# A change to a kernel

A Trainium2 kernel in raw Bass. Each change is traced through the code before it is run; then its result is given, and at the end why.

## The inputs

The reference program's inputs, by name, type and shape:

~~~text
x: float32 [32, 64, 1024]
itok_B_0_23: int32 [32]
itok_B_0_7: int32 [32]
L0_cond_W: float32 [1024, 1024]
L0_cond_b: float32 [1024]
L0_cond_lora_As: float32 [32, 1024, 16]
L0_cond_lora_Bs: float32 [32, 16, 1024]
L0_attn_wq: float32 [1024, 4096]
L0_attn_wk: float32 [1024, 1024]
L0_attn_wv: float32 [1024, 1024]
L0_attn_wo: float32 [4096, 1024]
L0_cond2_W: float32 [1024, 1024]
L0_cond2_Wr: float32 [8, 1024]
L0_cond2_A: float32 [8, 16, 1024]
L0_cond2_B: float32 [8, 1024, 16]
L0_ffn_base_w: float32 [1024, 1024]
L0_ffn_base_b: float32 [1024]
L0_ffn_A: float32 [64, 1024]
L0_ffn_B: float32 [16, 1024, 64]
L0_ffn_router_w: float32 [16, 1024]
~~~

## The kernel

This version passes the check below. Parts that the changes do not touch are left out, as marked.

~~~python
from contextlib import ExitStack
import numpy as np
import concourse.bass as bass
from concourse import mybir
F32 = mybir.dt.float32
F32R = mybir.dt.float32r
I32 = mybir.dt.int32
U32 = mybir.dt.uint32
ALU = mybir.AluOpType
ACT = mybir.ActivationFunctionType
AX = mybir.AxisListType
P = 128
D = 1024
KC = D // P
SEQ = 64
BATCH = 32
HALVES = 2
TOK = BATCH * SEQ // HALVES
NT = 512
TT = TOK // NT
TB = TOK // P
BPT = NT // P
HD = 128
NKV = 8
GQ = 4
# ... lines 26 to 35 left out
KB = 1024
# ... lines 37 to 53 left out
OB_ROWS = 1024
OKB = NKV * GQ * HD // OB_ROWS
T_W1 = 0
T_WO = len(W1_ORDER)
T_AR = T_WO + OKB * KC
# ... lines 59 to 68 left out
M_AF, M_AR = RF + EF, RF + EF + E2
# ... lines 70 to 73 left out
Q_3 = Q_WO + OKB * KC * TT
# ... lines 75 to 91 left out
def build(nc, x, ids1, ids2, b1, A1, B1, wq, wk, wv, wo, W2, B2, Wf, bf, arf, wr2, tw, consts,
          gates_d, m_d, c2_d, o_d, ws_d, out):
    assert D == TOK and KC == TB
    with ExitStack() as ctx:
        BASE = (nc.sbuf_base + 31) // 32 * 32
        at = [198 * KB]
        def sb(name, shape, dt=F32, offset=None):
            size = 4 * int(np.prod(shape[1:]))
# ... lines 100 to 106 left out
        CBH = {b: sb(f"{b}_hi", [P, 4 * NT], F32R, offset=16 * i * KB) for i, b in enumerate(places)}
        CBL = {b: sb(f"{b}_lo", [P, 4 * NT], F32R, offset=(16 * i + 8) * KB) for i, b in enumerate(places)}
        XTH = [sb(f"xt_hi{t}", [P, KC * NT], F32R, offset=o * KB) for t, o in enumerate((16, 112))]
        XTL = [sb(f"xt_lo{t}", [P, KC * NT], F32R, offset=o * KB) for t, o in enumerate((48, 128))]
        XTR = [sb(f"xt_raw{t}", [P, KC * NT], offset=o * KB) for t, o in enumerate((48, 128))]
        AH = sb("lora_a_hi", [P, TT * D], F32R, offset=64 * KB)
        AL = sb("lora_a_lo", [P, TT * D], F32R, offset=72 * KB)
# ... lines 114 to 123 left out
        VX = [sb(f"v_rows{t}", [P, NT], offset=(116 + 2 * t) * KB) for t in range(TT)]
        Q = [[sb(f"q_rot{r}{t}", [P, NT], offset=(122 + 4 * r + 2 * t) * KB) for t in range(TT)] for r in range(2)]
        K = sb("k_rot", [P, TOK], offset=130 * KB)
        VV = sb("v_tok", [P, TB * HD], offset=134 * KB)
        SM = [sb(f"probs{i}", [P, NT], offset=(142 + 4 * i) * KB) for i in range(2)]
        PT = [sb(f"probs_t{t}", [P, 2 * NT], offset=(148 + 4 * t) * KB) for t in range(TT)]
        OS_ = sb("o_out", [P, 2 * NT], offset=156 * KB)
        OH = [sb(f"o_hi{s}", [P, KC * TOK], F32R, offset=o * KB) for s, o in enumerate((0, 112))]
# ... lines 132 to 140 left out
        RAW = [sb(f"raw{i}", [P, D], offset=(160 + 4 * i) * KB) for i in range(2)]
        WH = [sb(f"w_hi{i}", [P, D], F32R, offset=(168 + 4 * i) * KB) for i in range(2)]
        WL = [sb(f"w_lo{i}", [P, D], F32R, offset=(176 + 4 * i) * KB) for i in range(2)]
        RAWP = sb("raw_pair", [P, 2 * D], offset=160 * KB)
        s_at = (168, 176, 172, 180, 184, 188, 192)
        SH = [sb(f"s_hi{i}", [P, NT], F32R, offset=s_at[i] * KB) for i in range(7)]
        SL = [sb(f"s_lo{i}", [P, NT], F32R, offset=(s_at[i] + 2) * KB) for i in range(7)]
# ... lines 148 to 172 left out
        GA = sb("gate_a", [P, TB * EF])
# ... lines 174 to 183 left out
        PJ = [ctx.enter_context(nc.psum_tensor(f"prod{i}", [P, NT], F32)) for i in range(4)]
        QB = PJ[2:] + PJ[:2]
        TP = [ctx.enter_context(nc.psum_tensor(f"turned{i}", [P, D], F32)) for i in range(2)]
        SCB, TBK = TP[0][:, 0:NT], TP[0][:, NT:2 * NT]
        OB = [TP[1][:, r * NT:(r + 1) * NT] for r in range(2)]
        def sem(name):
            return ctx.enter_context(nc.semaphore(name))
# ... lines 191 to 221 left out
        prod = sem("prod")
# ... lines 223 to 225 left out
        cb_sum = sem("cb_sum")
# ... lines 227 to 233 left out
        ws_out = sem("w_sums_out")
# ... lines 235 to 253 left out
        l_hi = sem("lora_hi")
        l_lo = sem("lora_lo")
# ... lines 256 to 283 left out
        def o_lows(s, tensors=None):
            return (OLP if tensors is None else tensors)[2 * s:2 * s + 2]
# ... lines 286 to 291 left out
        def raw_count(hf, i):
            loaded = [n for h in range(hf + 1) for n in range(i + 1 if h == hf else T_N)
                      if n != T_AR and n % 2 == i % 2]
            return 16 * len(loaded)
        def pair_no(hf, g, qd):
            return (hf * NKV + g) * QUADS + qd
        def q_done(n, i):
            return n * 7 + i + 1
        def quad_at(n, k):
            return n * 7 + k + 1
        def pair_count(n, h):
            gg, qd = divmod(n, QUADS)
            if h == 0 and gg >= NKV:
                return 16 * (4 * NKV + 3 * (gg - NKV) + 1 + qd)
            return 16 * (4 * gg + 2 + qd)
        def rotated_at(gg, qd, i):
            return 10 * gg + (0, 2, 6)[qd] + i + 1
        def qbase(hf):
            return hf * Q_N
# ... lines 311 to 319 stand in the diff
            return (i + 1) % 2
        def v_cols(t, m):
            return VX[t][:, m * 2 * P:(m + 1) * 2 * P].rearrange("p (s b k) -> p b s k", s=2, b=2)
        def o_lo_at(hf, kb, i):
            return (hf * OKB + kb) * 16 - 4 * (2 * hf + min(kb, 2)) + i + 1
        def o_parts(kb, m):
            if kb + 1 == OKB:
                return range(0)
            if kb == 0:
                return range((0, 4, 7, 10, 13)[m - 11], (4, 7, 10, 13, 16)[m - 11]) if m >= 11 else range(0)
            return range(2 * (m - 8), 2 * (m - 7)) if m >= 8 else range(0)
        def wo_q(kb, j, t):
            if kb == 0 and j < 2:
                return Q_WO + 2 * t + j
            return Q_WO + (kb * KC + j) * TT + t
        def wo_order(kb):
            jt = [(j, t) for j in range(KC) for t in range(TT)]
            return [(0, 0), (1, 0), (0, 1), (1, 1)] + jt[4:] if kb == 0 else jt
        @block.sync
        def _(sp):
# ... lines 340 to 377 left out
            def load_tile(hf, i, src):
                sp.dma_start(RAW[i % 2][:] if i < T_WO or i >= T_AR else view(RAW[i % 2][:], KC), src
                             ).then_inc(raw_in[i % 2], 16)
            for i in range(2, KC + 3):
# ... lines 382 to 391 left out
                elif i == KC:
# ... lines 393 to 395 left out
            def load_w1(hf, n):
                if n >= 2:
                    sp.wait_ge(w_lo, pool_no(hf, n - 2) + 1)
                elif hf:
# ... lines 400 to 406 left out
            def load_pair(n, hf, g, qd):
                dst = RAWP[:].rearrange("p (k m) -> p k m", k=KC)
                for h in range(2):
                    ks = slice(4 * h, 4 * h + 4)
                    if g == 0 and qd == 0:
                        sp.wait_ge(w_lo, pool_no(hf, T_WO - 2 + h) + 1)
                    elif h == 0 and hf == 0:
                        sp.wait_ge(s_sum, 4 * (n - 1) + 4)
                    elif h == 0:
                        sp.wait_ge(s_lo, 7 * (n - 1) + 1)
                    else:
                        sp.wait_ge(s_lo, 7 * (n - 1) + 6)
                    wide = 2 if hf == 0 or h == 1 else 1
                    if qd == QD_KV:
                        for s, w in enumerate((wk, wv)[:wide]):
                            sp.dma_start(dst[:, ks, s * P:(s + 1) * P],
                                         w.rearrange("(k p) n -> p k n", p=P)[:, ks, g * P:(g + 1) * P]
                                         ).then_inc(pair_in[h], 16)
                    else:
                        c = (g * GQ + 2 * (qd - 1)) * HD
# ... lines 427 to 433 stand in the diff
            def store_sums(n):
                sp.wait_ge(s_sum, 4 * n + 4)
                for k in range(4):
                    sp.dma_start(ws_d[n, k], WT[k][:]).then_inc(ws_out, 16)
            def load_sums(n, first):
                m = n - NKV * QUADS
                if first:
                    sp.wait_ge(ws_out, 64 * NKV * QUADS)
                for k, count in ((1, 3), (0, 4), (3, 5), (2, 7)):
                    if not first:
                        sp.wait_ge(s_lo, 7 * (n - 1) + count)
                    elif k == 1:
                        sp.wait_ge(cb_lo, C_N + C_AT["t1", 0])
                    elif k == 3:
                        sp.wait_ge(prod, qbase(1) + Q_WO)
                    sp.dma_start(WT[k][:], ws_d[m, k]).then_inc(ws_in[k], 16)
            def load_wo(hf, n):
                if n < 2:
                    sp.wait_ge(s_lo, 7 * (pair_no(hf, NKV - 1, QD_23)) + 7)
                else:
                    sp.wait_ge(w_lo, pool_no(hf, T_WO + n - 2) + 1)
                kb, j = n // KC, n % KC
                load_tile(hf, T_WO + n, wo.rearrange("(k p) n -> p k n", p=P)[:, kb * KC:(kb + 1) * KC,
                                                                              j * P:(j + 1) * P])
            def load_o(hf, kb):
# ... lines 459 to 461 left out
                elif kb == 1:
                    sp.wait_ge(o_stored, 16 * 4 * (hf + 1) * NKV)
                    sp.wait_ge(qprod, q_done(pair_no(hf, NKV - 1, QD_23), 6))
                else:
                    sp.wait_ge(prod, qbase(hf) + wo_q(kb - 2, KC - 1, TT - 1) + 1)
                for c in range(KC):
                    sp.dma_start(chunk_of(o_lows(kb % 2, OWP), c), o_d[kb * KC + c]).then_inc(o_in[c], 16)
# ... lines 469 to 472 left out
            for hf in range(HALVES):
                q_base = qbase(hf)
                sp.wait_ge(fold_prod, 3 * (KC + 1))
                if hf:
                    sp.wait_ge(prod, q_base)
# ... lines 478 to 481 left out
                load_b1(hf, 0, slice(0, D))
                for n in range(3, T_WO):
                    load_w1(hf, n)
                    if n == 6:
                        sp.wait_ge(prod, q_base + QN["c3.0"] + 1)
                        load_b1(hf, 1, slice(0, NT))
                    if n == 10:
                        sp.wait_ge(prod, q_base + QN["c7.0"] + 1)
                        load_b1(hf, 1, slice(NT, D))
                for g in range(NKV):
                    for qd in range(QUADS):
                        load_pair(pair_no(hf, g, qd), hf, g, qd)
                if hf == 0:
                    store_sums(NKV * QUADS - 1)
                load_wo(hf, 0)
                load_wo(hf, 1)
                load_o(hf, 0)
                load_x1(hf)
# ... lines 500 to 506 stand in the diff
                m_all_out(sp)
                def load_m(j):
                    if j == 0:
                        sp.wait_ge(w_lo, pool_no(hf, T_AR - 2) + 1)
                    else:
                        sp.wait_ge(w_lo_d, dve_no(hf, T_M + j - 2) + 1)
                    load_tile(hf, T_M + j, m_d[j])
                for j in range(4):
                    load_m(j)
                sp.wait_ge(taken, q_base + (Q3["gt1"] + 1 + 4))
                sp.dma_start(gates_d[0:E2, :], GT[0:E2, :]).then_inc(gates_out, 16)
                sp.wait_ge(gates_out, hf * 32 + 16)
                for e in range(E2):
                    sp.dma_start(GT[e * R2:(e + 1) * R2, :], gates_d[e:e + 1, :].to_broadcast([R2, TOK])
                                 ).then_inc(gates_in, 16)
                for j in range(4, 7):
                    load_m(j)
                sp.wait_ge(taken, q_base + (Q3["gf1"] + 1 + 4))
# ... lines 525 to 531 left out
                for s in range(KC):
                    sp.wait_ge(w_lo_d, dve_no(hf, T_B + s - 2) + 1)
                    load_tile(hf, T_B + s, tw[TW_B + s])
                    sp.wait_ge(prod, q_base + (Q_O + TT * (s - 2) + TT))
# ... lines 536 to 546 left out
        def _(pe):
            pe.wait_ge(ident_in, 16)
            def three(dst, wh, wl, xh, xl, start, stop):
                pe.matmul(dst, wh, xh, start=start, stop=False)
                pe.matmul(dst, wh, xl, start=False, stop=False)
                return pe.matmul(dst, wl, xh, start=False, stop=stop)
            def main(q, s, xh, xl, start=True, stop=True, m=P, chunk=lambda k: None):
                for k in range(KC):
                    chunk(k)
                    ws = slice(k * P, k * P + m)
                    mm = three(PJ[q % 4][0:m, :], WH[s][:, ws], WL[s][:, ws], xh(k), xl(k),
                               start and k == 0, stop and k == KC - 1)
                return mm
            def flat(tensor, t):
                return lambda k: tensor[:, k * TOK + t * NT:k * TOK + (t + 1) * NT]
            def parts(tensors, t):
                return lambda k: chunk_of(tensors, k, t)
# ... lines 564 to 569 left out
            for i in range(KC + 1):
                fold_bank(3 * i)
                pe.wait_ge(fold_in[fold_buf(i)], 16 * (i // 2 + 1))
                for k in range(KC):
                    mm = pe.matmul(PJ[3 * i % 4][:, 0:M_AF], RAW[fold_buf(i)][:, k * P:(k + 1) * P],
                                   ES[:, k * M_AF:(k + 1) * M_AF], start=(k == 0), stop=(k == KC - 1))
                mm.then_inc(fold_prod, 1)
                pe.wait_ge(fold_w, i + 1)
                hold(pe)
                for t in range(D // NT):
# ... lines 580 to 583 left out
                    main(3 * i + 1 + t, fold_buf(i), flat(XH, t), parts(XLP, t), chunk=chunk).then_inc(fold_prod, 1)
            for hf in range(HALVES):
                q_base = qbase(hf)
                def tile_ready(i):
                    if i < T_POOL:
                        pe.wait_ge(w_lo, pool_no(hf, i) + 1)
                    else:
                        pe.wait_ge(w_lo_d, dve_no(hf, i) + 1)
                    hold(pe)
                def bank_free(q):
                    if q_base + q >= 4:
                        pe.wait_ge(taken, q_base + q + 1)
                def c_main(n, chunk=lambda k: None):
                    j, t = W1_ORDER[n]
                    q = QN[f"c{j}.{t}"]
                    tile_ready(T_W1 + n)
                    bank_free(q)
                    mm = main(q, n % 2, tiled(XTH[t]), tiled(XTL[t]), stop=False, chunk=chunk)
                    if n < 2:
                        mm.then_inc(first_used, 1)
                def c_lora(n):
                    j, t = W1_ORDER[n]
                    pe.wait_ge(l_lo, lora_no(hf, n))
                    hold(pe)
                    three(PJ[QN[f"c{j}.{t}"] % 4][:], B1H[n % 3][:], B1L[:, j * P:(j + 1) * P], HMH[:],
                          HML[:, t * NT:(t + 1) * NT], False, True).then_inc(prod, 1)
                def h_lora(t):
                    q = QN[f"h{t}"]
                    bank_free(q)
                    for k in range(KC):
                        ws = slice(t * D + k * P, t * D + (k + 1) * P)
                        mm = three(PJ[q % 4][:], AH[:, ws], AL[:, ws], tiled(XTH[t])(k), tiled(XTL[t])(k),
                                   k == 0, k == KC - 1)
                    mm.then_inc(prod, 1)
                pe.wait_ge(xt_lo, xt_no(hf, 0, KC - 1))
                pe.wait_ge(fold_taken, 3 * (KC + 1) - 1)
                hold(pe)
                c_main(0)
                pe.wait_ge(fold_taken, 3 * (KC + 1))
                c_main(1)
                pe.wait_ge(a_lo, hf + 1)
                hold(pe)
                h_lora(0)
                c_main(2)
                for n in range(3):
                    c_lora(n)
                for n in range(3, T_WO):
# ... lines 631 to 636 left out
                def product(n, i, first):
# ... lines 638 to 641 left out
                    if i < 4 and first:
                        pe.wait_ge(taken, q_base + Q_WO - 4 + i + 1 + 4)
                    elif i == 0:
                        pe.wait_ge(quad_in, quad_at(n - 1, A_U3))
                    elif i in (1, 2) and not first and pq == QD_KV:
                        pe.wait_ge(quad_in, quad_at(n - 1, (A_C22, A_C21)[i - 1]))
                    elif i in (1, 2, 3) and not first:
                        pe.wait_ge(rs_in, rotated_at(pg, pq, 1 if pq == QD_KV else i))
                    elif i == 4:
                        pe.wait_ge(p1_in, n + 1)
                    elif i == 5:
                        pe.wait_ge(rs_in, rotated_at(gg, qd, 0))
                    elif i == 6:
                        pe.wait_ge(quad_in, quad_at(n, A_U2))
                    hold(pe)
                    for k in range(4):
                        if first:
                            pe.wait_ge(cb_lo, hf * C_N + C_AT[name, k])
                        ws, xs = slice(k * P, (k + 1) * P), slice(k * NT, (k + 1) * NT)
                        mm = three(QB[bank][:], SH[i][:, ws], SL[i][:, ws], CBH[name][:, xs], CBL[name][:, xs],
                                   k == 0, k == 3)
                    mm.then_inc(qprod, 1)
                def score(gg, p, t):
# ... lines 665 to 671 left out
                    for b in range(BPT):
                        for r in range(2):
                            for s in range(2):
                                c = b * P + s * SEQ
                                o = (b // 2) * 2 * P + r * P + (b % 2) * SEQ
                                mm = pe.matmul(SCB[s * SEQ:(s + 1) * SEQ, o:o + SEQ],
                                               Q[r][t][:, c:c + SEQ], K[:, t * NT + c:t * NT + c + SEQ],
                                               start=True, stop=True)
                    mm.then_inc(scores, 1)
                def turn_p(gg, p, t):
# ... lines 682 to 688 left out
                    for b in range(BPT):
                        mm = pe.transpose(TBK[:, b * P:(b + 1) * P], SM[v % 2][:, b * P:(b + 1) * P], ident)
                    mm.then_inc(p_turned, 1)
                def turn_v(gg):
# ... lines 693 to 697 left out
                    for t in range(TT):
                        for m in range(2):
                            for s in range(2):
                                o = t * NT + (2 * m + s) * P
                                mm = pe.transpose(TP[0][:, o:o + P], VX[t][:, o - t * NT:o - t * NT + P], ident)
                    mm.then_inc(v_turned, 1)
                def pv(gg, t, hb):
# ... lines 705 to 711 left out
                    for s in range(2):
                        for b in range(2):
                            rows = slice(b * SEQ, (b + 1) * SEQ)
                            vv = t * NT + (2 * hb + s) * HD
                            mm = pe.matmul(view(OB[b], GQ, s * SEQ, (s + 1) * SEQ), VV[rows, vv:vv + HD],
                                           pt[rows, hb, s], start=True, stop=True)
                    mm.then_inc(pv_done, 1)
# ... lines 719 to 741 left out
                                    pv(gg - 1, 1, 0)
                                if at_ == (QD_01, 6):
                                    pv(gg - 1, 1, 1)
                            if at_ == (QD_01, 5):
                                turn_v(gg)
                            if at_ == (QD_23, 1):
                                score(gg, 0, 0)
                            if at_ == (QD_23, 3):
                                score(gg, 0, 1)
                            if at_ == (QD_23, 6):
                                turn_p(gg, 0, 0)
                tile_ready(T_WO)
                tile_ready(T_WO + 1)
                for t in range(TT):
                    for j in range(2):
                        q = wo_q(0, j, t)
                        bank_free(q)
                        if q == Q_WO:
# ... lines 760 to 776 stand in the diff
                    else:
                        score(last_gg, 1, 1)
                        turn_p(last_gg, 1, 0)
                for kb in range(OKB):
                    s = kb % 2
                    for j in range(2 if kb == 0 else 0, KC):
                        tile_ready(T_WO + kb * KC + j)
                        for t in range(TT):
                            q = wo_q(kb, j, t)
                            bank_free(q)
                            def o_chunk(k):
                                if j == 0 and kb == 1 and t == 1 and k >= 4:
                                    pe.wait_ge(o_lo_d, 8 * hf + k + 1)
                                elif j == 0:
                                    pe.wait_ge(o_lo, o_lo_at(hf, kb, t * KC + k))
                            main(q, j % 2, flat(OH[s], t), parts(o_lows(s), t), chunk=o_chunk).then_inc(prod, 1)
                            if kb == 0:
                                m = 2 * j + t
                                if m == 4:
# ... lines 796 to 807 left out
                def small(t):
                    q = Q3[f"ar{t}"]
                    bank_free(q)
                    main(q, 0, flat(CH, t), flat(CL, t), m=M_AR, chunk=x1_chunk(t)).then_inc(prod, 1)
                def h2(t):
                    q = Q3[f"h{t}"]
                    bank_free(q)
                    main(q, 1, flat(CH, t), flat(CL, t)).then_inc(prod, 1)
                def by_token(name, source, m):
                    for t in range(TT):
# ... lines 818 to 821 left out
                        for b in range(BPT):
                            mm = pe.transpose(PJ[q % 4][:, b * m:(b + 1) * m],
                                              AF32[0:m, t * NT + b * P:t * NT + (b + 1) * P], ident[0:m, 0:m])
                        mm.then_inc(prod, 1)
                def gates_by_expert(name, e):
                    for t in range(TT):
                        q = Q3[f"{name}{t}"]
                        bank_free(q)
                        for b in range(BPT):
                            c = (t * BPT + b) * e
                            mm = pe.transpose(PJ[q % 4][0:e, b * P:(b + 1) * P], GA[:, c:c + e], ident)
                        mm.then_inc(prod, 1)
                def m_block(j, t):
# ... lines 835 to 838 left out
                    main(q, j % 2, flat(CH, t), flat(CL, t)).then_inc(prod, 1)
# ... lines 840 to 856 left out
                for t in range(TT):
                    q = Q3[f"bh{t}"]
                    bank_free(q)
                    pe.matmul(PJ[q % 4][0:M_AF, :], BA32[:], H2[:, t * NT:(t + 1) * NT], start=True, stop=True
                              ).then_inc(prod, 1)
# ... lines 862 to 871 left out
                for s in range(KC):
                    tile_ready(T_B + s)
                    for t in range(TT):
# ... lines 875 to 879 left out
                        main(q, s % 2, flat(XH, t), parts(XLP, t), stop=False, chunk=g_chunk)
# ... lines 881 to 883 left out
                        ts = slice(t * NT, (t + 1) * NT)
                        three(PJ[q % 4][:], BCH[s % 2][:], BCL[s % 2][:], H2H[:, ts], H2L[:, ts], False, True
                              ).then_inc(prod, 1)
        @block.scalar
        def _(act):
# ... lines 889 to 892 left out
            def w2_hi(i):
# ... lines 894 to 896 left out
                act.copy(WH[fold_buf(i)][:], RAW[fold_buf(i)][:]).then_inc(fold_hi, 1)
# ... lines 898 to 903 left out
            def x_hi(hf, t, k):
                act.wait_ge(x_in[t][k], 16 * (hf + 1))
                xs = slice(k * NT, (k + 1) * NT)
                act.copy(XTH[t][:, xs], XTR[t][:, xs]).then_inc(xt_hi, 1)
            def tile_hi(hf, i, free=None):
                act.wait_ge(raw_in[i % 2], raw_count(hf, i))
                if free is not None:
                    act.wait_ge(prod, qbase(hf) + free + 1)
                act.copy(WH[i % 2][:], RAW[i % 2][:]).then_inc(w_hi, 1)
# ... lines 913 to 931 left out
            for hf in range(HALVES):
                q_base = qbase(hf)
                def is_prod(q):
                    act.wait_ge(prod, q_base + q + 1)
                act.wait_ge(a_in, 16 * TT * SPT * (hf + 1))
                if hf:
                    act.wait_ge(prod, qbase(hf))
# ... lines 939 to 941 left out
                def c_hi(j):
                    is_prod(QN[f"c{j}.0"])
                    dst = CBH["b11" if j < 4 else "b21"][:, (j % 4) * NT:(j % 4 + 1) * NT]
                    act.activation(dst, PJ[QN[f"c{j}.0"] % 4][:], ACT.Identity, bias=B1C[:, j:j + 1]
# ... lines 946 to 949 left out
                    for k in range(4 * n, 4 * n + 4):
                        x_hi(hf, 1, k)
                def hm_high(t):
                    act.wait_ge(taken, q_base + QN[f"h{t}"] + 1 + 4)
                    if t:
                        act.wait_ge(prod, q_base + QN["c7.0"] + 1)
                    act.copy(HMH[:], HM[:, t * NT:(t + 1) * NT]).then_inc(l_hi, 1)
                def b1_high(n):
                    j, t = W1_ORDER[n]
                    act.wait_ge(b1_in, 16 * SPT * (3 * hf + 1 + (0 if t == 0 else 1 + (j >= 4))))
                    if n >= 3:
                        pj, pt = W1_ORDER[n - 3]
                        act.wait_ge(prod, q_base + QN[f"c{pj}.{pt}"] + 1)
                    elif hf:
                        act.wait_ge(gates_in_sb, 2 * hf)
                    act.copy(B1H[n % 3][:], B1S[:, j * P:(j + 1) * P]).then_inc(l_hi, 1)
                hm_high(0)
                b1_high(0)
# ... lines 968 to 980 stand in the diff
                    if i < 2:
                        act.wait_ge(pair_in[i], pair_count(n, i))
                    if g0:
                        act.wait_ge(prod, q_base + Q_WO - (1 if i < 2 else 0))
                        if i == 6:
                            act.wait_ge(cb_lo, hf * C_N + C_AT["t2", 3])
                    else:
                        act.wait_ge(qprod, q_done(n - 1, i))
                    src = {0: raw3[:, 0:4, 0:P], 1: raw3[:, 4:8, 0:P], 2: view(WT[1][:], 4), 4: view(WT[0][:], 4),
                           3: view(WT[3][:], 4), 5: raw3[:, 4:8, P:2 * P], 6: view(WT[2][:], 4)}[i]
                    sums = {2: 2, 4: 1, 3: 3 if g0 else 4, 6: 4 if g0 else 3}
                    if i in sums and hf == 0:
                        act.wait_ge(s_sum, 4 * n + sums[i])
                    elif i in sums:
                        k = {2: 1, 4: 0, 3: 3, 6: 2}[i]
                        act.wait_ge(ws_in[k], 16 * (n - NKV * QUADS + 1))
                    act.copy(view(SH[i][:], 4), src).then_inc(s_hi, 1)
                for j in range(4):
# ... lines 999 to 1005 stand in the diff
                    q = QN[f"c{j + 4}.1"]
                    is_prod(q)
                    xs = slice(j * NT, (j + 1) * NT)
                    act.activation(CBH["b22"][:, xs], PJ[q % 4][:], ACT.Identity, bias=B1C[:, j + 4:j + 5]
                                   ).then_inc(cb_hi, 1)
                    if j == 3:
                        s_high(pair_no(hf, 0, 0), 2)
# ... lines 1013 to 1019 stand in the diff
                def p1_copy(n):
                    act.wait_ge(qprod, q_done(n, PR_1))
                    if n:
                        act.wait_ge(quad_in, quad_at(n - 1, A_C12))
                    act.copy(X0[:], QB[(7 * n + PR_1) % 4][:]).then_inc(p1_in, 1)
                def exps(v):
                    act.wait_ge(nmax_in, v + 1)
                    for c in range(8):
                        r = (v % 2) * 8 + c
                        ss = SM[v % 2][:, c * SEQ:(c + 1) * SEQ]
                        ins = act.activation(ss, ss, ACT.Exp, bias=NMX[:, r:r + 1], scale=SM_SCALE,
                                             accum_out=SUM[:, r:r + 1])
                    ins.then_inc(exp_in, 1)
                def p_out(v):
                    gg, p, t = v // 4, v // 2 % 2, v % 2
                    act.wait_ge(p_turned, v + 1)
                    if gg:
                        act.wait_ge(pv_done, 4 * (gg - 1) + 2 * t + 2)
# ... lines 1038 to 1058 left out
                def o_high(kb, i):
                    t, c = i // KC, i % KC
                    act.wait_ge(o_in[c], 16 * (hf * OKB + kb + 1))
# ... lines 1062 to 1064 left out
                    act.copy(OH[s][:, c * TOK + t * NT:c * TOK + (t + 1) * NT], chunk_of(o_lows(s, OWP), c, t)
# ... lines 1066 to 1069 left out
                for g in range(NKV):
                    gg = hf * NKV + g
                    for qd in range(QUADS):
                        n = pair_no(hf, g, qd)
                        more = not (g == NKV - 1 and qd == QD_23)
                        for i in range(7):
# ... lines 1076 to 1081 left out
                            elif more and i != 3:
# ... lines 1083 to 1110 left out
                            if not more:
                                if i == 2:
                                    act.wait_ge(qprod, q_done(last, 1))
                                    tile_hi(hf, T_WO)
                                if i == 3:
                                    act.wait_ge(qprod, q_done(last, 3))
                                    tile_hi(hf, T_WO + 1)
# ... lines 1118 to 1122 left out
                for kb in range(OKB):
                    for j in range(KC):
                        n = kb * KC + j
                        for t in range(TT):
# ... lines 1127 to 1143 left out
                            if kb == OKB - 1:
                                act.wait_ge(taken, q_base + wo_q(kb, j, t) + 1 + 4)
                                xs = slice(j * TOK + t * NT, j * TOK + (t + 1) * NT)
                                act.copy(CH[:, xs], X1[:, xs]).then_inc(x1_hi, 1)
                            if t == TT - 1 and n + 2 < OKB * KC:
                                tile_hi(hf, T_WO + n + 2, wo_q(kb, j, t))
                            for i in o_parts(kb, 2 * j + t):
                                o_high(kb + 1, i)
                            if kb == OKB - 1 and j == KC - 2 and t == TT - 1:
                                act.wait_ge(prod, q_base + wo_q(kb, j, t) + 1)
                                act.copy(view(WH[0][:], KC, 0, M_AR), view(AR32[:], KC)).then_inc(w_hi, 1)
# ... lines 1155 to 1186 left out
                def c2_high(s):
                    act.wait_ge(c2_in[s % 2], 16 * (hf * (KC // 2) + s // 2 + 1))
                    if s >= 2:
                        act.wait_ge(prod, q_base + Q_O + TT * (s - 2) + TT)
                    act.copy(BCH[s % 2][:], BC[s % 2][:]).then_inc(c2_hi, 1)
                act.wait_ge(prod, q_base + Q_O)
# ... lines 1193 to 1210 left out
        def _(pool):
            def tile_lo(hf, i):
                pool.wait_ge(w_hi, tile_no(hf, i) + 1)
                pool.tensor_tensor(WL[i % 2][:], RAW[i % 2][:], WH[i % 2][:].bitcast(F32), ALU.subtract
                                   ).then_inc(w_lo, 1)
            for hf in range(HALVES):
# ... lines 1217 to 1219 left out
                for n in range(2, T_WO):
                    tile_lo(hf, n)
                raw3 = RAWP[:].rearrange("p (k m) -> p k m", k=KC)
                a11, a12 = raw3[:, 0:4, 0:P], raw3[:, 4:8, 0:P]
                a21, a22 = raw3[:, 0:4, P:2 * P], raw3[:, 4:8, P:2 * P]
                s1, s2, s4, s3 = (view(WT[k][:], 4) for k in range(4))
                for n in range(pair_no(hf, 0, 0), pair_no(hf, 0, 0) + NKV * QUADS):
                    first = n == pair_no(hf, 0, 0)
                    def low(i, src, count):
                        pool.wait_ge(s_hi, 7 * n + count)
                        pool.tensor_tensor(view(SL[i][:], 4), src, view(SH[i][:].bitcast(F32), 4), ALU.subtract
                                           ).then_inc(s_lo, 1)
                    if hf:
                        low(0, a11, 1)
                        low(1, a12, 2)
                        low(2, s2, 3)
                        low(4, s1, 4)
                        low(3, s3, 5)
                        low(5, a22, 6)
                        low(6, s4, 7)
                        continue
                    if first:
# ... lines 1242 to 1263 stand in the diff
                        low(3, s3, 5)
                        pool.tensor_tensor(s4, a12, s2, ALU.subtract).then_inc(s_sum, 1)
                        low(5, a22, 6)
                        pool.wait_ge(s_sum, 4 * n + 4)
                        low(6, s4, 7)
                        continue
                    pool.tensor_tensor(s4, a12, s2, ALU.subtract).then_inc(s_sum, 1)
                    low(4, s1, 4)
                    pool.tensor_tensor(s3, a11, a21, ALU.subtract).then_inc(s_sum, 1)
                    pool.wait_ge(s_sum, 4 * n + 4)
                    low(3, s3, 5)
                    low(5, a22, 6)
                    low(6, s4, 7)
                def o_low(kb, i):
                    t, c = i // KC, i % KC
                    s = kb % 2
                    pool.wait_ge(o_hi, (hf * OKB + kb) * 16 + i + 1)
                    pool.tensor_tensor(chunk_of(o_lows(s), c, t), chunk_of(o_lows(s, OWP), c, t),
                                       OH[s][:, c * TOK + t * NT:c * TOK + (t + 1) * NT].bitcast(F32), ALU.subtract
                                       ).then_inc(o_lo, 1)
                tile_lo(hf, T_WO)
                tile_lo(hf, T_WO + 1)
                for i in range(KC + 4):
                    o_low(0, i)
                for kb in range(OKB):
                    for j in range(KC):
                        n = kb * KC + j
                        if n + 2 < OKB * KC:
                            tile_lo(hf, T_WO + n + 2)
# ... lines 1293 to 1296 left out
                pool.tensor_tensor(view(WL[0][:], KC, 0, M_AR), view(AR32[:], KC),
                                   view(WH[0][:].bitcast(F32), KC, 0, M_AR), ALU.subtract).then_inc(w_lo, 1)
# ... lines 1299 to 1303 left out
        def _(dve):
# ... lines 1305 to 1310 left out
            def w2_lo(i):
                dve.wait_ge(fold_hi, (1, KC + 2)[i] if i < 2 else WF_N + 1 + i)
                dve.tensor_tensor(WL[fold_buf(i)][:], RAW[fold_buf(i)][:], WH[fold_buf(i)][:].bitcast(F32),
                                  ALU.subtract).then_inc(fold_w, 1)
            def take(i, n):
                q = 3 * i + n
                dve.wait_ge(fold_prod, q + 1)
                if n == 0:
                    dst = AR32[:, i * M_AR:i * M_AR + M_AF] if i < KC else BA32[:]
                    ins = dve.tensor_copy(dst, PJ[q % 4][:, 0:M_AF])
                else:
# ... lines 1322 to 1324 left out
                    ins = dve.tensor_copy(MT[:, c:c + NT], PJ[q % 4][:])
# ... lines 1326 to 1349 left out
            def x_lo(hf, t, k):
                dve.wait_ge(xt_hi, xt_no(hf, t, k))
                xs = slice(k * NT, (k + 1) * NT)
# ... lines 1353 to 1362 left out
            for hf in range(HALVES):
# ... lines 1364 to 1366 left out
                def is_prod(q):
                    dve.wait_ge(prod, q_base + (q + 1))
                dve.wait_ge(a_hi, hf + 1)
                dve.tensor_tensor(AL[:], AWS[hf][:], AH[:].bitcast(F32), ALU.subtract).then_inc(a_lo, 1)
                def h_mask(t):
# ... lines 1372 to 1374 left out
                    dve.tensor_tensor(view(HM[:, t * NT:(t + 1) * NT], SPT), view(PJ[q % 4][:], SPT),
                                      CT[:, C_LORA:C_LORA + SPT].unsqueeze(2).to_broadcast([P, SPT, SEQ]),
                                      ALU.mult).then_inc(taken, 1)
                def c_raw(name, j, dst):
                    q = QN[name]
                    is_prod(q)
                    dve.tensor_scalar(dst, PJ[q % 4][:], B1C[:, j:j + 1], None, ALU.add).then_inc(taken, 1)
                    return q_base + q + 1 + 4
                def cb_low(name, k, src):
                    xs = slice(k * NT, (k + 1) * NT)
# ... lines 1385 to 1387 left out
                def hm_low(t):
                    dve.wait_ge(l_hi, masked_no(hf, t))
                    ts = slice(t * NT, (t + 1) * NT)
                    dve.tensor_tensor(HML[:, ts], HM[:, ts], HMH[:].bitcast(F32), ALU.subtract).then_inc(l_lo, 1)
                def b1_low(n):
                    js = slice(W1_ORDER[n][0] * P, (W1_ORDER[n][0] + 1) * P)
                    dve.wait_ge(l_hi, lora_no(hf, n))
                    dve.tensor_tensor(B1L[:, js], B1S[:, js], B1H[n % 3][:].bitcast(F32), ALU.subtract
                                      ).then_inc(l_lo, 1)
                h_mask(0)
                hm_low(0)
                b1_low(0)
                b1_low(1)
                b1_low(2)
                for k in range(KC):
                    x_lo(hf, 1, k)
                for j in range(KC):
                    if j == 4:
                        h_mask(1)
                    name = "b11" if j < 4 else "b21"
# ... lines 1408 to 1426 stand in the diff
                    cb_low("b22", j, CE[1][:])
                    dve.wait_ge(cb_sum, cs + 1)
                    dve.tensor_tensor(CE[1][:], CE[1][:], CR[j][:], ALU.subtract).then_inc(cb_sum, 1)
                    dve.wait_ge(cb_sum, cs + 3)
                    dve.tensor_tensor(CR[j + 4][:], CR[j + 4][:], CE[1][:], ALU.subtract).then_inc(cb_sum, 1)
                    cb_low("t1", j, CR[j][:])
                    cb_low("t3", j, CE[0][:])
                    cb_low("t2", j, CE[1][:])
                    dve.wait_ge(cb_sum, cs + 4)
                    cb_low("t4", j, CR[j + 4][:])
                hd2 = HD // 2
                cos = CT[:, C_COS:C_COS + SEQ].unsqueeze(1).to_broadcast([P, SPT, SEQ])
                def rotate(src, dst, turn):
                    if turn > 1:
                        dve.wait_ge(rotated, turn - 1)
                    s3 = view(src, SPT)
                    dve.tensor_tensor(view(dst, SPT), s3, cos, ALU.mult)
                    for a, b in ((0, hd2), (hd2, 0)):
                        sin = CT[b:b + hd2, C_SIN:C_SIN + SEQ].unsqueeze(1).to_broadcast([hd2, SPT, SEQ])
# ... lines 1446 to 1458 left out
                def mask(v):
# ... lines 1460 to 1462 left out
                    ms = slice((v % 2) * 8, (v % 2 + 1) * 8)
# ... lines 1464 to 1469 left out
                def normalise(v):
                    ms = slice((v % 2) * 8, (v % 2 + 1) * 8)
# ... lines 1472 to 1477 left out
                for g in range(NKV):
                    gg = hf * NKV + g
                    for qd in range(QUADS):
# ... lines 1481 to 1509 left out
                        if kv:
                            if gg:
                                dve.wait_ge(v_turned, gg)
                            for which, i, t in ((A_C22, PR_5, 1), (A_C21, PR_4, 0)):
                                dve.wait_ge(qprod, q_done(n, i))
                                for m in range(2):
                                    xs = slice(m * 2 * P, (m + 1) * 2 * P)
# ... lines 1517 to 1531 left out
                def last_parts(kb):
                    for c in range(4, KC):
                        dve.wait_ge(o_hi, (hf * OKB + kb) * 16 + KC + c + 1)
                        dve.tensor_tensor(chunk_of(o_lows(kb), c, 1), chunk_of(o_lows(kb, OWP), c, 1),
                                          OH[kb][:, c * TOK + NT:(c + 1) * TOK].bitcast(F32), ALU.subtract
                                          ).then_inc(o_lo_d, 1)
                last_parts(0)
                for kb in range(OKB):
                    if kb == 1:
                        last_parts(1)
                    for j, t in wo_order(kb):
                        q = wo_q(kb, j, t)
                        xs = slice(j * TOK + t * NT, j * TOK + (t + 1) * NT)
# ... lines 1545 to 1547 left out
                        else:
                            dve.wait_ge(taken, q_base + wo_q(kb - 1, j, t) + 1 + 4)
                        dve.tensor_tensor(X1[:, xs], PJ[q % 4][:], X1[:, xs], ALU.add).then_inc(taken, 1)
# ... lines 1551 to 1556 left out
                        if kb == OKB - 1:
# ... lines 1558 to 1560 left out
                def tile_lo(i):
                    dve.wait_ge(w_hi, tile_no(hf, i) + 1)
                    dve.tensor_tensor(WL[i % 2][:], RAW[i % 2][:], WH[i % 2][:].bitcast(F32), ALU.subtract
# ... lines 1564 to 1567 left out
                def m_take(j, t):
                    q = Q3[f"m{j}{t}"]
                    is_prod(q)
                    xs = slice(j * TOK + t * NT, j * TOK + (t + 1) * NT)
                    dve.scalar_tensor_tensor(out=X1[:, xs], in0=PJ[q % 4][:], scalar=BFC[:, j:j + 1], in1=X1[:, xs],
# ... lines 1573 to 1578 left out
                def h2_take(t):
                    q = Q3[f"h{t}"]
                    is_prod(q)
                    dve.tensor_copy(H2[:, t * NT:(t + 1) * NT], PJ[q % 4][:]).then_inc(taken, 1)
                def take_gates(name, e):
                    for t in range(TT):
                        q = Q3[f"{name}{t}"]
                        is_prod(q)
                        dve.tensor_copy(GT[0:e, t * NT:(t + 1) * NT], PJ[q % 4][0:e, :]).then_inc(taken, 1)
                for t in range(TT):
                    q = Q3[f"ar{t}"]
                    is_prod(q)
                    dve.tensor_copy(AF32[0:M_AR, t * NT:(t + 1) * NT], PJ[q % 4][0:M_AR, :]).then_inc(taken, 1)
                h2_take(0)
                m_lo(0)
                for t in range(TT):
# ... lines 1595 to 1597 left out
                    dve.tensor_tensor(view(LG[:, t * c:(t + 1) * c], BPT),
                                      view(PJ[q % 4][:, 0:BPT * M_AR], BPT, M_AF, M_AR),
# ... lines 1600 to 1648 left out
                for t in range(TT):
                    q = Q3[f"bh{t}"]
                    is_prod(q)
                    ts = slice(t * NT, (t + 1) * NT)
                    dve.tensor_tensor(AF32[0:M_AF, ts], PJ[q % 4][0:M_AF, :], AF32[0:M_AF, ts], ALU.add
                                      ).then_inc(taken, 1)
                m_take(2, 1)
                for t in range(TT):
                    q = Q3[f"lf{t}"]
                    is_prod(q)
                    dve.tensor_copy(view(LG[:, t * BPT * EF:(t + 1) * BPT * EF], BPT),
                                    view(PJ[q % 4][:, 0:BPT * M_AF], BPT, RF, M_AF)).then_inc(taken, 1)
# ... lines 1661 to 1710 left out
                for s in range(KC):
# ... lines 1712 to 1717 left out
                    for t in range(TT):
# ... lines 1719 to 1721 left out
                        dve.tensor_tensor(OT[t][:], PJ[q % 4][:], X1[:, s * TOK + t * NT:s * TOK + (t + 1) * NT],
# ... lines 1723 to 1770 left out
~~~

## The check

Each version is built for the chip and then run in the instruction-level simulator with its race detector on. The run must end, and the outputs must be finite and agree with the reference within bounds. A version can fail by a data race, a semaphore race, a deadlock, NaN or inf, wrong values, a read of memory that it has not written, or a refusal by the build. The simulator fills memory that was never written with NaN and refuses most reads of bytes that still belong to an earlier tile.

## Change 1, to the kernel above

~~~diff
--- before.py
+++ after.py
@@ -311,9 +311,9 @@
         def xt_no(hf, t, k):
             return (hf * TT + t) * KC + k + 1
         def lora_no(hf, n):
-            return hf * (T_WO + TT) + n + 2 + (n >= KC)
+            return hf * (T_WO + TT) + n + 2 + (n > KC)
         def masked_no(hf, t):
-            return hf * (T_WO + TT) + 1 + t * (KC + 1)
+            return hf * (T_WO + TT) + 1 + t * (KC + 2)
         def c2_no(hf, s):
             return hf * (KC + 1) + s + 2
         def fold_buf(i):
@@ -427,7 +427,7 @@
                         sp.dma_start(dst[:, ks, 0:wide * P],
                                      wq.rearrange("(k p) n -> p k n", p=P)[:, ks, c:c + wide * HD]
                                      ).then_inc(pair_in[h], 16)
-                    if h == 0 and n and hf == 0:
+                    if h == (1 if n == 1 else 0) and n and hf == 0:
                         store_sums(n - 1)
                 if hf:
                     load_sums(n, g == 0 and qd == 0)
@@ -500,7 +500,7 @@
                 for n in range(2, OKB * KC):
                     kb, j = (n - 2) // KC, (n - 2) % KC
                     load_wo(hf, n)
-                    if j == (3 if kb == 0 else 0) and kb + 1 < OKB:
+                    if j == (5 if kb == 0 else 0) and kb + 1 < OKB:
                         load_o(hf, kb + 1)
                 sp.wait_ge(w_lo, pool_no(hf, T_AR - 1) + 1)
                 load_tile(hf, T_A2, tw[TW_A2])
@@ -760,17 +760,21 @@
                             pe.wait_ge(quad_in, quad_at(pair_no(hf, NKV - 1, QD_23), A_U3))
                         else:
                             pe.wait_ge(rs_in, rotated_at(last_gg, QD_23, q - Q_WO))
-                    for k in range(KC):
-                        if t == 1 and k >= 4:
+                    if t == 0:
+                        jk = [(j, k) for k in range(KC) for j in range(2)]
+                    else:
+                        jk = [x for n in range(4) for x in ((0, 2 * n), (0, 2 * n + 1), (1, n))]
+                        jk += [(1, k) for k in range(4, KC)]
+                    for j, k in jk:
+                        if j == 0 and t == 1 and k >= 4:
                             pe.wait_ge(o_lo_d, 8 * hf + k - 3)
-                        else:
+                        elif j == 0:
                             pe.wait_ge(o_lo, o_lo_at(hf, 0, t * KC + k))
-                        for j in range(2):
-                            ws = slice(k * P, (k + 1) * P)
-                            mm = three(PJ[wo_q(0, j, t) % 4][:], WH[j][:, ws], WL[j][:, ws], flat(OH[0], t)(k),
-                                       parts(o_lows(0), t)(k), k == 0, k == KC - 1)
-                            if k == KC - 1:
-                                mm.then_inc(prod, 1)
+                        ws = slice(k * P, (k + 1) * P)
+                        mm = three(PJ[wo_q(0, j, t) % 4][:], WH[j][:, ws], WL[j][:, ws], flat(OH[0], t)(k),
+                                   parts(o_lows(0), t)(k), k == 0, k == KC - 1)
+                        if k == KC - 1:
+                            mm.then_inc(prod, 1)
                     if t == 0:
                         turn_p(last_gg, 0, 1)
                         score(last_gg, 1, 0)
@@ -968,13 +972,13 @@
                 b1_high(1)
                 b1_high(2)
                 for n in range(KC):
+                    if n == KC - 1:
+                        hm_high(1)
                     c_hi(n)
                     if n >= 2:
                         tile_hi(hf, n + 2, QN[f"c{n}.0"])
-                    if n + 3 < KC:
+                    if n + 3 <= KC:
                         b1_high(n + 3)
-                hm_high(1)
-                b1_high(KC)
                 raw3 = RAWP[:].rearrange("p (k m) -> p k m", k=KC)
                 def s_high(n, i):
                     g0 = n == pair_no(hf, 0, 0)
@@ -999,7 +1003,10 @@
                     n = KC + 2 * j
                     if n + 2 < T_WO:
                         tile_hi(hf, n + 2, QN[f"c{j}.1"])
-                    b1_high(n + 1)
+                    if j == 0:
+                        b1_high(n + 1)
+                    if n + 2 < T_WO:
+                        b1_high(n + 2)
                     if j == 3:
                         s_high(pair_no(hf, 0, 0), 0)
                         s_high(pair_no(hf, 0, 0), 1)
@@ -1013,7 +1020,7 @@
                         s_high(pair_no(hf, 0, 0), 4)
                     if n + 3 < T_WO:
                         tile_hi(hf, n + 3, QN[f"c{j + 4}.1"])
-                        b1_high(n + 2)
+                        b1_high(n + 3)
                     for i, (name, src) in enumerate((("t1", CR[j]), ("t3", CE[0]), ("t2", CE[1]), ("t4", CR[j + 4]))):
                         act.wait_ge(cb_sum, hf * 16 + 4 * j + i + 1)
                         act.copy(CBH[name][:, xs], src[:]).then_inc(cb_hi, 1)
@@ -1242,22 +1249,24 @@
                         pool.wait_ge(cb_lo, hf * C_N + C_AT["t1", 0])
                     else:
                         pool.wait_ge(s_lo, 7 * n)
-                        pool.wait_ge(ws_out, 64 * n)
+                    early = first or n == 1
                     for h in range(2):
                         pool.wait_ge(pair_in[h], pair_count(n, h))
-                    if first:
-                        low(0, a11, 1)
-                        low(1, a12, 2)
+                        if early:
+                            low(h, (a11, a12)[h], h + 1)
+                    if not first:
+                        pool.wait_ge(ws_out, 64 * n)
                     pool.tensor_tensor(s1, a21, a22, ALU.add).then_inc(s_sum, 1)
                     pool.wait_ge(s_sum, 4 * n + 1)
                     pool.tensor_tensor(s2, s1, a11, ALU.subtract).then_inc(s_sum, 1)
-                    if not first:
+                    if not early:
                         low(0, a11, 1)
                         low(1, a12, 2)
                     pool.wait_ge(s_sum, 4 * n + 2)
                     low(2, s2, 3)
                     if first:
                         pool.wait_ge(prod, q_base + Q_WO)
+                        pool.wait_ge(cb_sum, hf * 16 + 16)
                         pool.tensor_tensor(s3, a11, a21, ALU.subtract).then_inc(s_sum, 1)
                         low(4, s1, 4)
                         pool.wait_ge(s_sum, 4 * n + 3)
@@ -1408,19 +1417,22 @@
                     dve.wait_ge(cb_hi, hf * C_N + C_AT[name, j % 4])
                     dve.wait_ge(taken, c_raw(f"c{j}.0", j, CR[j][:]))
                     cb_low(name, j % 4, CR[j][:])
-                    if j + 3 < KC:
+                    if j + 3 <= KC:
                         b1_low(j + 3)
-                hm_low(1)
-                b1_low(KC)
+                    if j == KC - 2:
+                        hm_low(1)
                 for j in range(4):
                     if j:
                         dve.wait_ge(cb_lo, hf * C_N + C_AT["t2", j - 1])
                     c_raw(f"c{j}.1", j, CE[0][:])
-                    b1_low(KC + 2 * j + 1)
+                    if j == 0:
+                        b1_low(KC + 1)
+                    if j < 3:
+                        b1_low(KC + 2 * j + 2)
                     dve.wait_ge(cb_hi, hf * C_N + C_AT["b22", j])
                     dve.wait_ge(taken, c_raw(f"c{j + 4}.1", j + 4, CE[1][:]))
                     if j < 3:
-                        b1_low(KC + 2 * j + 2)
+                        b1_low(KC + 2 * j + 3)
                     cs = hf * 16 + 4 * j
                     dve.tensor_tensor(CR[j][:], CE[0][:], CR[j][:], ALU.subtract).then_inc(cb_sum, 1)
                     dve.tensor_tensor(CE[0][:], CE[1][:], CE[0][:], ALU.subtract).then_inc(cb_sum, 1)
~~~

### Trace

1. Hunks in order.
- `lora_no`, `masked_no`: targets on `l_hi` and `l_lo` for W1 items n (n = 8 alters) and for the t = 1 masked LoRA half.
- `load_pair`: for n = 1, `store_sums(0)` moves after the h = 1 load (`ws_out`, `pair_in`).
- `load_o(hf, 1)`: issued at j = 5 instead of 3 (`o_in`, OWP places).
- PE Wo start: order of (j, k) for t = 0 and 1; banks `PJ[wo_q % 4]`, waits `o_lo`, `o_lo_d`.
- ACT first loop: `hm_high(1)` moves before `c_hi(7)`; `b1_high(8)` moves to n = 5 (`HMH`, `B1H`, `l_hi`).
- ACT second loop: `b1_high` moved one item earlier (two hunks).
- Pool: `early` lows for n = 1, `ws_out` wait later, added `cb_sum` wait.
- DVE: `b1_low(8)` at j = 5, `hm_low(1)` at the end of j = 6, later `b1_low` one earlier (`HML`, `B1L`, `l_lo`).

2. Count `l_hi` in half 0. `hm_high(0)` gives 1 and `b1_high(0..2)` gives 2 to 4. The loop has `if n + 3 <= KC`, so n = 0..5 runs `b1_high(3..8)`, giving 5 to 10. At n = 7, `hm_high(1)` gives 11. Then `b1_high(9)` gives 12.
The formulas: `lora_no(0, 7)` = 9, `lora_no(0, 8)` = 10, `masked_no(0, 1)` = 1 + 10 = 11, `lora_no(0, 9)` = 12. They match the ACT order. With 16 + 2 increments per half, half 1 is shifted by 18 and matches too.

3. Count `l_lo`. `hm_low(0)` is 1, `b1_low(0..2)` 2 to 4, `b1_low(3..8)` for j = 0..5 is 5 to 10, `hm_low(1)` after j = 6 is 11, and `b1_low(9)` is 12. The same numbering holds. In the second loop, j = 0 gives 9, 10, 11, j = 1 gives 12, 13, j = 2 gives 14, 15, j = 3 none. ACT gives the same sequence: `b1_high(9)`, then 10, 11, then 12, 13, then 14, 15. The order agrees item by item.

4. Can the DVE hang in `hm_low(1)`? It waits for `hm_high(1)`, which waits for `prod` of c7.0. `c_lora(7)` needs `l_lo >= 9`, given at DVE j = 4. Tile 7 is split at ACT n = 5. The bank for c7.0 needs the take four products back, and the DVE has already taken c6.0. `c_hi(7)` comes afterward on ACT and waits for the same c7.0. No cycle appears.

5. `b1_high(8)` at ACT n = 5: is its source loaded and its slot free? `W1_ORDER[8]` is the first t = 1 item, column block 0. The second B1 load is issued in SP at n = 6, after `prod` of c3.0, and `load_w1(6)` needs only tile 4 low. The slot `B1H[2]` was last used by item 5, and `b1_high` waits for its `prod`. `B1L[:, 0:P]` was last read by c0.0. Closed.

6. Who protects the t = 1 operands of item 8? PE `c_lora(8)` has
`pe.wait_ge(l_lo, lora_no(hf, n))`, then `three(..., HMH[:], HML[:, t * NT:(t + 1) * NT], False, True)`.
Before the change that target was 11, with `hm_low(1)` at 10, so one count covered both `b1_low(8)` and `hm_low(1)`. After it the target is 10, which `b1_low(8)` meets by itself at DVE j = 5. `hm_low(1)`, at 11, is a later instruction that waits for `l_hi >= 11`. The wait no longer covers `HML[:, 512:1024]`, nor the `HMH` rewrite by `hm_high(1)`.

7. Does another wait in the chain before `c_lora(8)` order them? `c_main(8)` runs `tile_ready(8)`: tile 8 is split by ACT at n = 6, before `hm_high(1)` at n = 7. `bank_free` for c0.1 asks for the take of the product four places earlier; the DVE takes c6.0 before it issues `hm_low(1)`, and the next take, c7.0, comes after. With c7.0 the product just before c0.1, four back is earlier than c6.0, so that take says nothing about `hm_low(1)`. The waits for `x` concern `xt_lo`, incremented before the j loop. None covers it.
Lines 631 to 636 of the PE loop are left out. They are unchanged, and the old `c_lora` count had no need of a further wait. If they merely call `c_main(n)` and `c_lora(n)`, with `h_lora(1)` somewhere, nothing else orders the two.

8. The concrete conflict: `prod` of c7.0 lets ACT write `HMH` and then DVE write `HML`'s second half, while PE goes on to c0.1 and reads both with `l_lo` already at 10. `c_main(8)` is 24 matmuls, so the writes may well land first in time, but no semaphore says so. The Trainium skill's overview states that the engines run in parallel and synchronize only through semaphores. The accesses are unordered on SBUF: ACT write against PE read of `HMH`, DVE write against PE read of `HML`. `c_lora(9)` waits for 12 and is safe; only item 8 in each half is exposed.

9. The remaining B1 ring: `b1_high(10)` reuses slot 1 after item 7, `b1_high(11)` slot 2 after item 8, each with its `prod` wait. The third B1 load is issued after c7.0, and `b1_high(9)` waits for it. `load_w1(10)` before that load needs tile 8 low, available. Closed.

10. `store_sums(0)` after the h = 1 load: that load waits for `s_lo >= 6`, given in Pool's pair 0. Pool for n = 1 now runs `low(0)` and `low(1)` once each half has arrived, then waits for `ws_out >= 64` before rewriting `WT`. ACT's copies 0 and 1 need only `pair_in` and earlier `qprod`. The counts `7 * 1 + 1` and `7 * 1 + 2` keep their order. No loop between SP and Pool.

11. Pool's added wait for `cb_sum >= hf * 16 + 16`: the DVE makes four increments for each j, sixteen per half. The last is at j = 3 and needs `cb_hi` of b22, which ACT does before `s_high(…, 2)`; that needs `s_sum` 2, already given before the wait. `s_high(…, 4)` needs only sum 1. No cycle in the printed lines.

12. PE Wo order. For t = 0 the pairs are (0,0), (1,0), ... (0,7), (1,7). For t = 1 they are (0,0), (0,1), (1,0), (0,2), (0,3), (1,1), ... (0,7), (1,3), (1,4) to (1,7). Each j = 1 chunk follows the j = 0 wait for that chunk, and j = 0 finishes first, so `prod` increments keep their order. The two open groups use different banks, so one `start` does not clear the other's bits.

13. `load_o(hf, 1)` at j = 5 follows `load_wo(7)`, which needs tile Wo 5 low; ACT splits that after item j = 3, t = 1 (m = 7), and `o_parts(0, m)` first asks for block 1 at m = 11. Closed.

14. Weighing: the deadlock, count and ring questions close. The fault left is item 8 in `c_lora`, whose `l_lo` target dropped from 11 to 10 while the masked half moved to 11. It is an ordering gap on every schedule, which the race detector should meet in half 0 before any comparison of values. Only an unseen wait in the PE loop would remove it. The forecast is a data race on `HMH` or `HML`.

Verdict before the run: it fails with a data race (chance of passing: 12 in 100).

### Result

The version failed with a data race.

~~~text
RaceCondition: Single-core race (core 0)
READ(h_masked_hi_161) without proper synchronization with prior op WRITE(h_masked_hi_161) which is Activation instruction #78, but this READ is only synchronized with Activation instructions through #77.
Prior Instruction I-17577 : ACT TensorCopy wait:S[prod]>=10 out=[dt.float32r@h_masked_hi_161_set:[[512, 128], [1, 512]]] in=[dt.float32@h_masked_82_set+512:[[1024, 128], [1, 512]]]  update:S[lora_hi]++1
Current Instruction I-3506 :  PE Matmult out=[dt.float32@prod2_set:[[512, 128], [1, 512]]] in=[dt.float32r@h_masked_hi_161_set:[[512, 128], [1, 512]], dt.float32r@b1_hi2_177_set:[[128, 128], [1, 128]]] start_tensor_calc=False stop_tensor_calc=False tile_size=(128, 128) tile_position=(0, 0) 
~~~

## Trying a fix

Step 6 found it. ACT #78, the `h_masked_hi` write after `prod >= 10`, is `hm_high(1)`; PE I-3506 is item 8's `c_lora` read using `b1_hi2`. Its target must be 11 for item 8 alone; changing `lora_no` would also shift `b1_low(8)`'s correct `l_hi` wait.

~~~diff
--- before.py
+++ after.py
@@ -604,5 +604,5 @@
                 def c_lora(n):
                     j, t = W1_ORDER[n]
-                    pe.wait_ge(l_lo, lora_no(hf, n))
+                    pe.wait_ge(l_lo, lora_no(hf, n) + (n == KC))
                     hold(pe)
                     three(PJ[QN[f"c{j}.{t}"] % 4][:], B1H[n % 3][:], B1L[:, j * P:(j + 1) * P], HMH[:],
~~~

Count 11 is raised by `hm_low(1)`, which itself waits for `hm_high(1)`, so item 8 sees both `HMH` and the second half of `HML`. Items from 9 on already wait for 12 or more. `hm_low(1)` needs only c7.0 and the masked half, both due before c0.1, so no cycle appears. The risk left is a second fault in left-out lines, such as the Wo or O buffer order, that the early stop hid. Chance of passing: 88 in 100.

The patched version passed the check.

The run bears out that count 11 orders item 8, and the check met no second fault; the patched version was not run on a chip. It cures the fault, keeps the whole change and gives up only the unsafe overlap. "must be 11" holds for half 0: half 1 needs 29, which the patch gives. "needs only c7.0 and the masked half" is false: `l_hi` 11 also comes after `b1_high(8)`.

## Why change 1 failed

In the passing kernel `hm_low(1)` came before `b1_low(8)` on the DVE, so the wait for 11 in half 0 covered both producers. After the change `b1_low(8)` gives 10 and `hm_low(1)` gives 11, while `c_lora(8)` waits only for 10.

The deciding rule is in the code's counts and the Trainium skill's overview, which says engines run in parallel and synchronize only through semaphores. On a chip PE could read the old `HMH` or `HML`, giving wrong sums (not run).

The trace in hindsight. The forecast was right, and by the true cause; step 6 decided it. Steps 7 and 14 depended on left-out lines 631 to 636; the message settles that nothing there orders the `HMH` read. Step 7 also took c7.0 as the product just before c0.1; `prod>=10` with `prod2` fits indices 9 and 10. The message names `HMH` only; the `HML` half of step 8 follows from the same count but was not run separately. Steps 4, 5 and 9 to 13 are compatible with the patched version's pass, which keeps those changes.

To carry over. When two producers on one counting semaphore swap order, recompute every consumer that relied on the later count to cover both. Where it needs both and nothing else orders it after the one that now comes later, its wait must reach at least the larger of the two new counts.
